# A change to a kernel

A Trainium2 kernel in Tile for eight cores. Each change is traced through the code before it is run; then its result is given, and at the end why.

## The inputs

From the reference program:

~~~python
kernel_name = 'mk_xattn_ffn_d1_seqx_r8_167d5c'
~~~

The reference program's inputs, by name, type and shape, before any split over the cores:

~~~text
x: bfloat16 [32, 128, 128]
ctx_1024: bfloat16 [32, 128, 128]
L0_xattn_Wq: bfloat16 [128, 128]
L0_xattn_bq: bfloat16 [128]
L0_xattn_Wk: bfloat16 [128, 128]
L0_xattn_bk: bfloat16 [128]
L0_xattn_Wv: bfloat16 [128, 128]
L0_xattn_bv: bfloat16 [128]
L0_xattn_Wo: bfloat16 [128, 128]
L0_xattn_bo: bfloat16 [128]
L0_ffn_w_g: bfloat16 [8, 128]
L0_ffn_c_fc: bfloat16 [8, 128, 512]
L0_ffn_c_proj: bfloat16 [8, 512, 128]
~~~

## The kernel

This version passes the check below. Lines that stand in the diff are not repeated here, as marked.

~~~python
import concourse.bass as bass
import concourse.tile as tile
from concourse import mybir
from concourse.masks import make_identity, make_upper_triangular
F32 = mybir.dt.float32
I32 = mybir.dt.int32
BF = mybir.dt.bfloat16
H = mybir.dt.float16
ALU = mybir.AluOpType
ACTF = mybir.ActivationFunctionType
AX = mybir.AxisListType
ET = mybir.EngineType
NB = 4
E = 8
CAP = 1280.0
GROUPS = [list(range(8))]
RSQ8 = 8.0 ** -0.5
DEN_MAX = 1e30
def input_shard_spec():
    ax = ("core_a", "core_b", "hbm")
    return {"x": (ax, None, None), "ctx_1024": (ax, None, None)}
def kernel(tc, ins, outs):
    nc = tc.nc
    V, S, G, T = nc.vector, nc.scalar, nc.gpsimd, nc.tensor
    out = outs[0][:]
# ... lines 26 to 31 stand in the diff
        ps = es.enter_context(tc.tile_pool(name="ps", bufs=1, space=bass.MemoryType.PSUM))
# ... lines 33 to 39 stand in the diff
        cr = ins["ctx_1024"].rearrange("b p c -> p b c")
        nc.sync.dma_start(out=x[:, 0:2, :], in_=xr[:, 0:2, :])
        nc.scalar.dma_start(out=ctx[:, 0:2, :], in_=cr[:, 0:2, :])
        wts = {}
        def ldw(n, eng):
            t = cst.tile([128, 128], BF, name="w" + n)
            eng.dma_start(out=t[:], in_=ins["L0_xattn_" + n])
# ... lines 47 to 60 stand in the diff
        wg = cst.tile([8, 128], BF, name="wg")
        nc.sync.dma_start(out=wg[:], in_=ins["L0_ffn_w_g"])
        wfc = cst.tile([128, E, 512], BF, name="wfc")
# ... lines 64 to 139 stand in the diff
        x1h = cst.tile([128, NB, 128], H, name="x1h")
# ... lines 141 to 225 stand in the diff
                T.matmul(out=pl[:, i * 8:i * 8 + 8], lhsT=tv[:, i, :], rhs=wgT[:], start=True, stop=True)
# ... lines 227 to 250 stand in the diff
                    o = pr[:, (2 * hb + i) * 16:(2 * hb + i) * 16 + 16]
# ... lines 252 to 257 stand in the diff
            S.activation(out=ex[:], in_=d[:], func=ACTF.Exp)
            p = wk.tile([128, NB, 2], F32, name="pp")
# ... lines 260 to 267 stand in the diff
            off = wk.tile([128, 16], F32, name="off")
            V.tensor_reduce(out=off[:], in_=pm[:], axis=AX.X, op=ALU.add)
# ... lines 270 to 342 stand in the diff
            for bb in range(2):
                G.affine_select(out=perm[:, i, bb, :], in_=perm[:, i, bb, :], pattern=[[-2, 128]],
                                compare_op=ALU.not_equal, fill=1.0, base=128 * bb - i, channel_multiplier=1)
        ltc = cst.tile([128, 8, 8], F32, name="ltc")
        G.memset(ltc[:], 1.0)
        G.affine_select(out=ltc[:], in_=ltc[:], pattern=[[1, 8], [-1, 8]], compare_op=ALU.is_gt, fill=0.0, base=0,
                        channel_multiplier=0)
# ... lines 350 to 378 stand in the diff
~~~

## The check

Each version is built for the chip and then run in the instruction-level simulator with its race detector on. The run must end, and the outputs must be finite and agree with the reference within bounds. A version can fail by a data race, a semaphore race, a deadlock, NaN or inf, wrong values, a read of memory that it has not written, or a refusal by the build. The simulator fills memory that was never written with NaN and refuses most reads of bytes that still belong to an earlier tile. Tile gives a tile its slot at its first write; tiles of one tag take their slots in the order in which the code first writes them, while other ready work may be reordered; a deadlock over slots is found when the kernel is built. The race detector takes semaphore waits and drains, with what follows from them, as order. Queue order serves between TensorE's matmuls and transposes, except in the row-tile case below; on another engine it does not order a compute instruction's write after an earlier compute instruction's read, whatever the distance. It also counts as data races, when nothing orders them, two engines on one PSUM bank and 32-partition quadrant, reads included; two matmuls from different row tiles of one tiling mode into one bank and quadrant; and two Pool instructions in which different Q7 cores both read or both write the same 16 partitions, the cores being counted from each operand's start partition. A wait on an engine's compute instruction covers its earlier compute instructions. Most reads of SBUF or PSUM bytes last written under another tensor's name are refused, padding included.

## Change 1, to the kernel above

~~~diff
--- before.py
+++ after.py
@@ -26,6 +26,7 @@
     ins = {k: v[:] for k, v in ins.items()}
     from contextlib import ExitStack
     with ExitStack() as es:
+        es.enter_context(tc.manual_schedule(engines={ET.PE, ET.Activation, ET.DVE, ET.Pool}))
         cst = es.enter_context(tc.tile_pool(name="cst", bufs=1))
         wk = es.enter_context(tc.tile_pool(name="wk", bufs=2))
         ffp = es.enter_context(tc.tile_pool(name="ffp", bufs=3))
@@ -33,7 +34,11 @@
         def big():
             return ps.tile([128, 1024], F32, tag="big", bufs=2, name="big")
         def sm(dt=F32, cols=512):
-            return ps.tile([128, cols], dt, tag="sm", bufs=3, name="sm")
+            return ps.tile([128, cols], dt, tag="sm", bufs=1, name="sm")
+        def yd_(dt=F32, cols=512):
+            return ps.tile([128, cols], dt, tag="yd", bufs=2, name="yd")
+        def acc_(dt=F32, cols=512):
+            return ps.tile([128, cols], dt, tag="acc", bufs=1, name="acc")
         x = cst.tile([128, NB, 128], BF, name="x")
         ctx = cst.tile([128, NB, 128], BF, name="ctx")
         xr = ins["x"].rearrange("b p c -> p b c")
@@ -47,14 +52,16 @@
             wts[n] = t
         ldw("Wk", nc.scalar)
         ldw("Wq", nc.sync)
-        nc.sync.dma_start(out=x[:, 2:4, :], in_=xr[:, 2:4, :])
-        nc.scalar.dma_start(out=ctx[:, 2:4, :], in_=cr[:, 2:4, :])
         bia = {}
-        for n in ("bk", "bq", "bv"):
+        def ldb(n):
             t = cst.tile([128, 1], BF, name="b" + n)
             nc.sync.dma_start(out=t[:], in_=ins["L0_xattn_" + n].rearrange("(p o) -> p o", o=1))
             bia[n] = t
+        ldb("bq")
+        nc.sync.dma_start(out=x[:, 2:4, :], in_=xr[:, 2:4, :])
+        nc.sync.dma_start(out=ctx[:, 2:4, :], in_=cr[:, 2:4, :])
         ldw("Wv", nc.sync)
+        ldb("bv")
         ldw("Wo", nc.sync)
         bo = cst.tile([128, 128], BF, name="bo")
         nc.sync.dma_start(out=bo[:], in_=ins["L0_xattn_bo"].partition_broadcast(128))
@@ -64,76 +71,82 @@
         wpj = cst.tile([128, E, 4, 128], BF, name="wpj")
         for e0 in (0, 4):
             nc.sync.dma_start(out=wfc[:, e0:e0 + 4, :], in_=ins["L0_ffn_c_fc"][e0:e0 + 4].rearrange("e c f -> c e f"))
-        for e0 in (0, 4):
             nc.sync.dma_start(
                 out=wpj[:, e0:e0 + 4, :, :],
                 in_=ins["L0_ffn_c_proj"][e0:e0 + 4].rearrange("e (p j) c -> p e j c", j=4),
             )
         identb = cst.tile([128, 128], BF, name="identb")
         make_identity(nc, identb[:])
+        mh = cst.tile([128, NB], F32, name="mh")
+        G.memset(mh[:], -0.5)
+        cmask = cst.tile([128, 4, 4, 4, 8], BF, name="cmask")
+        V.memset(cmask[:], 0.0)
+        for m in range(4):
+            V.memset(cmask[:, m, :, m, :], 1.0)
         ident = cst.tile([128, 128], H, name="ident")
         V.tensor_copy(out=ident[:], in_=identb[:])
-        mh = cst.tile([128, NB], F32, name="mh")
-        G.memset(mh[:], -0.5)
-        R = cst.tile([128, 32], F32, name="R")
-        V.tensor_reduce(out=R[:], in_=identb[:].rearrange("p (j m) -> p m j", j=4), axis=AX.X, op=ALU.add)
-        msk = cst.tile([128, 4], F32, name="msk")
-        V.tensor_reduce(out=msk[:], in_=R[:].rearrange("p (m d) -> p m d", m=4), axis=AX.X, op=ALU.add)
-        mskb = cst.tile([128, 4], BF, name="mskb")
-        V.tensor_copy(out=mskb[:], in_=msk[:])
-        vaug = cst.tile([128, NB, 16, 9], BF, name="vaug")
-        G.memset(vaug[:], 1.0)
-        def layernorm(src, nb, dst, tagp):
-            mv = wk.tile([128, nb, 2], F32, name=tagp + "mv")
-            for i in range(nb):
-                st = wk.tile([128, 6], F32, name=tagp + "st", tag=tagp + "st", bufs=2)
+        def flat(ap):
+            return ap.rearrange("p b t -> p (b t)")
+        def ln_stats(src, tag):
+            mv = cst.tile([128, 2, 2], F32, name=tag + "mv")
+            sts = []
+            for i in range(2):
+                st = cst.tile([128, 6], F32, name=f"{tag}st{i}")
                 V.bn_stats(out=st[:], in_=src[:, i, :])
-                V.bn_aggr(out=mv[:, i, :], in_=st[:])
-            rs = wk.tile([128, nb], F32, name=tagp + "rs")
+                sts.append(st)
+            for i in range(2):
+                V.bn_aggr(out=mv[:, i, :], in_=sts[i][:])
+            rs = cst.tile([128, 2], F32, name=tag + "rs")
             V.tensor_scalar_add(out=rs[:], in0=mv[:, :, 1], scalar1=1e-5)
-            G.tensor_tensor(out=rs[:], in0=rs[:], in1=mh[:, 0:nb], op=ALU.pow)
-            for i in range(nb):
+            G.tensor_tensor(out=rs[:], in0=rs[:], in1=mh[:, 0:2], op=ALU.pow)
+            return mv, rs
+        def ln_apply(src, dst, mv, rs):
+            for i in range(2):
                 V.tensor_scalar(out=dst[:, i, :], in0=src[:, i, :], scalar1=mv[:, i, 0:1], scalar2=rs[:, i:i + 1],
                                 op0=ALU.subtract, op1=ALU.mult)
-        def transposes(src, nb, dt):
-            pt = sm(dt, 1024)
-            for i in range(nb):
+        def transposes(pt, src, dt):
+            for i in range(2):
                 T.transpose(out=pt[:, i * 128:(i + 1) * 128], in_=src[:, i, :], identity=(identb if dt == BF else ident)[:])
-            return pt
         ctxT = cst.tile([128, NB, 128], BF, name="ctxT")
         xn = cst.tile([128, NB, 128], H, name="xn")
         xnT = cst.tile([128, NB, 128], H, name="xnT")
         Km = cst.tile([128, NB, 4, 128], H, name="Km")
         QT = cst.tile([128, NB, 128], H, name="QT")
-        bks = cst.tile([128, 4], F32, name="bks")
-        V.tensor_scalar(out=bks[:], in0=msk[:], scalar1=bia["bk"][:], scalar2=None, op0=ALU.mult)
-        def flat(ap):
-            return ap.rearrange("p b t -> p (b t)")
-        def qkv(hb):
-            bs = slice(2 * hb, 2 * hb + 2)
-            layernorm(x[:, bs, :], 2, xn[:, bs, :], "l1")
-            pt = transposes(ctx[:, bs, :], 2, BF)
-            S.activation(out=flat(ctxT[:, bs, :]), in_=pt[:, 0:256], func=ACTF.Copy)
-            pk = sm()
-            T.matmul(out=pk[:, 0:256], lhsT=wts["Wk"][:], rhs=flat(ctxT[:, bs, :]), start=True, stop=True)
-            pt2 = transposes(xn[:, bs, :], 2, H)
-            pkv = pk[:, 0:256].rearrange("p (b k) -> p b k", b=2)
+        Wkm = cst.tile([128, 4, 128], BF, name="Wkm")
+        vaug = cst.tile([128, NB, 16, 9], BF, name="vaug")
+        h0, h1 = slice(0, 2), slice(2, 4)
+        def kproj(b, copy):
+            pk = yd_()
             for m in range(4):
-                if m % 2 == 0:
-                    V.tensor_scalar(out=Km[:, bs, m, :], in0=pkv, scalar1=bia["bk"][:], scalar2=mskb[:, m:m + 1],
-                                    op0=ALU.add, op1=ALU.mult)
-                else:
-                    S.activation(out=Km[:, bs, m, :], in_=pkv, func=ACTF.Identity, bias=bks[:, m:m + 1],
-                                 scale=msk[:, m:m + 1])
-            V.tensor_copy(out=flat(xnT[:, bs, :]), in_=pt2[:, 0:256])
-            pq = sm()
+                T.matmul(out=pk[:, m * 128:(m + 1) * 128], lhsT=Wkm[:, m, :], rhs=ctxT[:, b, :], start=True, stop=True)
+            if copy == "act":
+                S.activation(out=Km[:, b].rearrange("p m k -> p (m k)"), in_=pk[:], func=ACTF.Copy)
+            else:
+                V.tensor_copy(out=Km[:, b].rearrange("p m k -> p (m k)"), in_=pk[:])
+        def qproj(bs):
+            pq = acc_()
             T.matmul(out=pq[:, 0:256], lhsT=wts["Wq"][:], rhs=flat(xnT[:, bs, :]), start=True, stop=True)
-            V.tensor_scalar(out=flat(QT[:, bs, :]), in0=pq[:, 0:256], scalar1=bia["bq"][:], scalar2=None, op0=ALU.add)
+            return pq
+        def vproj(bs):
             pv = sm()
             for i in range(2):
-                T.matmul(out=pv[:, i * 128:(i + 1) * 128], lhsT=ctxT[:, 2 * hb + i, :], rhs=wts["Wv"][:],
-                         start=True, stop=True)
+                T.matmul(out=pv[:, i * 128:(i + 1) * 128], lhsT=ctxT[:, bs.start + i, :], rhs=wts["Wv"][:], start=True, stop=True)
             V.tensor_copy(out=vaug[:, bs, :, 0:8], in_=pv[:, 0:256].rearrange("p (b h d) -> p b h d", b=2, h=16))
+        st0 = ln_stats(x[:, h0, :], "l10")
+        pt = sm(BF, 1024)
+        transposes(pt, ctx[:, h0, :], BF)
+        S.activation(out=flat(ctxT[:, h0, :]), in_=pt[:, 0:256], func=ACTF.Copy)
+        V.tensor_tensor(out=Wkm[:], in0=wts["Wk"][:].unsqueeze(1).to_broadcast([128, 4, 128]),
+                        in1=cmask[:].rearrange("p m j n d -> p m (j n d)"), op=ALU.mult)
+        kproj(0, "act")
+        kproj(1, "act")
+        ln_apply(x[:, h0, :], xn[:, h0, :], *st0)
+        ptx = sm(H, 1024)
+        transposes(ptx, xn[:, h0, :], H)
+        V.tensor_copy(out=flat(xnT[:, h0, :]), in_=ptx[:, 0:256])
+        pq = qproj(h0)
+        V.tensor_scalar(out=flat(QT[:, h0, :]), in0=pq[:, 0:256], scalar1=bia["bq"][:], scalar2=None, op0=ALU.add)
+        G.memset(vaug[:], 1.0)
         x1 = cst.tile([128, NB, 128], F32, name="x1")
         xn2 = cst.tile([128, NB, 128], H, name="xn2")
         xn2T = cst.tile([128, NB, 128], H, name="xn2T")
@@ -141,85 +154,108 @@
         lg = cst.tile([128, NB, E], F32, name="lg")
         t8 = cst.tile([128, NB, E], F32, name="t8")
         dn = cst.tile([128, NB, 16], F32, name="dn")
-        def finish_attention(b, Et, flagged):
-            av = sm()
-            avv = av[:, 0:144].rearrange("p (h d) -> p h d", h=16)
+        Ets = {}
+        def scores(b, jp):
+            if jp == 0:
+                Ets[b] = wk.tile([128, 16, 128], BF, name="Et")
+            s = big()
+            for m in range(4):
+                for j in (2 * jp, 2 * jp + 1):
+                    r = slice(32 * j, 32 * j + 32)
+                    T.matmul(out=s[:, (j % 2) * 512 + m * 128:(j % 2) * 512 + m * 128 + 128], lhsT=Km[r, b, m, :],
+                             rhs=QT[r, b, :], start=True, stop=True)
+            S.activation(out=Ets[b][:, 8 * jp:8 * jp + 8, :], in_=s[:].rearrange("p (h q) -> p h q", h=8),
+                         func=ACTF.Exp, scale=RSQ8)
+        cns, cTs = {}, {}
+        def av(b):
+            a = yd_()
+            avv = a[:, 0:144].rearrange("p (h d) -> p h d", h=16)
+            for h in range(16):
+                T.matmul(out=avv[:, h, :], lhsT=Ets[b][:, h, :], rhs=vaug[:, b, h, :], start=True, stop=True)
+            ri = wk.tile([128, 16], F32, name="ri")
+            V.reciprocal(out=ri[:], in_=avv[:, :, 8])
+            cn = wk.tile([128, 128], H, name="cn")
+            cns[b] = cn
+            V.tensor_tensor(out=cn[:].rearrange("p (h d) -> p h d", h=16), in0=avv[:, :, 0:8],
+                            in1=ri[:].unsqueeze(2).to_broadcast([128, 16, 8]), op=ALU.mult)
+            V.tensor_tensor(out=dn[:, b, :], in0=avv[:, :, 8], in1=ri[:], op=ALU.max)
+        def ctr(b):
+            ct = sm(H, 1024)
+            T.transpose(out=ct[:, 0:128], in_=cns[b][:], identity=ident[:])
+            cT = wk.tile([128, 128], H, name="cT")
+            cTs[b] = cT
+            V.tensor_scalar(out=cT[:], in0=ct[:, 0:128], scalar1=bia["bv"][:], scalar2=None, op0=ALU.add)
+        def wo_(b):
+            po = sm()
+            T.matmul(out=po[:, 0:128], lhsT=cTs[b][:], rhs=wts["Wo"][:], start=True, stop=True)
+            V.tensor_tensor(out=x1[:, b, :], in0=po[:, 0:128], in1=xb[:, b, :], op=ALU.add)
+        def slow_attention(b):
+            Et = wk.tile([128, 16, 128], BF, name="EtS", bufs=1)
+            NM = wk.tile([128, 4, 32], H, name="NM", bufs=1)
+            V.memset(NM[:], 0.0)
+            for j in range(4):
+                s = acc_()
+                r = slice(32 * j, 32 * j + 32)
+                T.matmul(out=s[:], lhsT=QT[r, b, :], rhs=Km[r, b, :, :].rearrange("p m k -> p (m k)"), start=True, stop=True)
+                V.tensor_reduce(out=NM[:, j, 0:4], in_=s[:].rearrange("p (m k) -> p m k", m=4), axis=AX.X, op=ALU.max,
+                                negate=True)
+            mt = acc_(H, 1024)
+            T.transpose(out=mt[:, 0:128], in_=NM[:].rearrange("p j m -> p (j m)"), identity=ident[:])
+            mT = wk.tile([128, 128], H, name="mT", bufs=1)
+            V.tensor_copy(out=mT[:], in_=mt[:, 0:128])
+            for j in range(4):
+                s = acc_()
+                r = slice(32 * j, 32 * j + 32)
+                for m in range(4):
+                    o = s[:, m * 128:m * 128 + 128]
+                    T.matmul(out=o, lhsT=Km[r, b, m, :], rhs=QT[r, b, :], start=True, stop=False)
+                    T.matmul(out=o, lhsT=sel[r, m, :], rhs=mT[r, :], start=False, stop=True)
+                S.activation(out=Et[:, 4 * j:4 * j + 4, :], in_=s[:].rearrange("p (h q) -> p h q", h=4), func=ACTF.Exp, scale=RSQ8)
+            a = acc_()
+            avv = a[:, 0:144].rearrange("p (h d) -> p h d", h=16)
             for h in range(16):
                 T.matmul(out=avv[:, h, :], lhsT=Et[:, h, :], rhs=vaug[:, b, h, :], start=True, stop=True)
-            ri = wk.tile([128, 16], F32, name="ri")
+            ri = wk.tile([128, 16], F32, name="riS", bufs=1)
             V.reciprocal(out=ri[:], in_=avv[:, :, 8])
-            if flagged:
-                V.tensor_tensor(out=dn[:, b, :], in0=avv[:, :, 8], in1=ri[:], op=ALU.max)
-            cn = wk.tile([128, 128], H, name="cn")
+            cn = wk.tile([128, 128], H, name="cnS", bufs=1)
             V.tensor_tensor(out=cn[:].rearrange("p (h d) -> p h d", h=16), in0=avv[:, :, 0:8],
                             in1=ri[:].unsqueeze(2).to_broadcast([128, 16, 8]), op=ALU.mult)
-            ct = sm(H, 1024)
+            ct = acc_(H, 1024)
             T.transpose(out=ct[:, 0:128], in_=cn[:], identity=ident[:])
-            cT = wk.tile([128, 128], H, name="cT")
+            cT = wk.tile([128, 128], H, name="cTS", bufs=1)
             V.tensor_scalar(out=cT[:], in0=ct[:, 0:128], scalar1=bia["bv"][:], scalar2=None, op0=ALU.add)
-            po = sm()
+            po = acc_()
             T.matmul(out=po[:, 0:128], lhsT=cT[:], rhs=wts["Wo"][:], start=True, stop=True)
             V.tensor_tensor(out=x1[:, b, :], in0=po[:, 0:128], in1=xb[:, b, :], op=ALU.add)
-        def fast_scores(b):
-            Et = wk.tile([128, 16, 128], BF, name="Et")
-            for jp in range(2):
-                s = big()
-                for m in range(4):
-                    for j in (2 * jp, 2 * jp + 1):
-                        r = slice(32 * j, 32 * j + 32)
-                        T.matmul(out=s[:, (j % 2) * 512 + m * 128:(j % 2) * 512 + m * 128 + 128], lhsT=Km[r, b, m, :],
-                                 rhs=QT[r, b, :], start=True, stop=True)
-                S.activation(out=Et[:, 8 * jp:8 * jp + 8, :], in_=s[:].rearrange("p (h q) -> p h q", h=8),
-                             func=ACTF.Exp, scale=RSQ8)
-            return Et
-        def slow_attention(b):
-            Et = wk.tile([128, 16, 128], BF, name="Et")
-            NM = wk.tile([128, 4, 32], H, name="NM")
-            V.memset(NM[:], 0.0)
-            for jp in range(2):
-                s = big()
-                for j in (2 * jp, 2 * jp + 1):
-                    r = slice(32 * j, 32 * j + 32)
-                    T.matmul(out=s[:, (j % 2) * 512:(j % 2) * 512 + 512], lhsT=QT[r, b, :],
-                             rhs=Km[r, b, :, :].rearrange("p m k -> p (m k)"), start=True, stop=True)
-                V.tensor_reduce(out=NM[:, 2 * jp:2 * jp + 2, 0:4], in_=s[:].rearrange("p (j m k) -> p j m k", j=2, m=4),
-                                axis=AX.X, op=ALU.max, negate=True)
-            mt = sm(H, 1024)
-            T.transpose(out=mt[:, 0:128], in_=NM[:].rearrange("p j m -> p (j m)"), identity=ident[:])
-            mT = wk.tile([128, 128], H, name="mT")
-            V.tensor_copy(out=mT[:], in_=mt[:, 0:128])
-            for jp in range(2):
-                s = big()
-                for m in range(4):
-                    for j in (2 * jp, 2 * jp + 1):
-                        r = slice(32 * j, 32 * j + 32)
-                        o = s[:, (j % 2) * 512 + m * 128:(j % 2) * 512 + m * 128 + 128]
-                        T.matmul(out=o, lhsT=Km[r, b, m, :], rhs=QT[r, b, :], start=True, stop=False)
-                        T.matmul(out=o, lhsT=sel[r, m, :], rhs=mT[r, :], start=False, stop=True)
-                S.activation(out=Et[:, 8 * jp:8 * jp + 8, :], in_=s[:].rearrange("p (h q) -> p h q", h=8),
-                             func=ACTF.Exp, scale=RSQ8)
-            finish_attention(b, Et, False)
-        def fallback(bs):
-            b0, n = bs[0], len(bs)
+        flags = {}
+        def flag(hb):
             mx = wk.tile([128, 1], F32, name="mx")
-            V.tensor_reduce(out=mx[:], in_=dn[:, b0:b0 + n, :], axis=AX.XY, op=ALU.max)
+            V.tensor_reduce(out=mx[:], in_=dn[:, 2 * hb:2 * hb + 2, :], axis=AX.XY, op=ALU.max)
             fl = wk.tile([128, 1], H, name="fl")
             V.tensor_scalar(out=fl[:], in0=mx[:], scalar1=DEN_MAX, scalar2=None, op0=ALU.is_gt)
-            pf = sm()
+            pf = acc_()
             T.matmul(out=pf[:, 0:1], lhsT=ones[:], rhs=fl[:], start=True, stop=True)
             fi = wk.tile([128, 1], I32, name="fi")
+            flags[hb] = fi
             V.tensor_copy(out=fi[:], in_=pf[:, 0:1])
-            val = nc.values_load(fi[0:1, 0:1], engines=(ET.PE, ET.DVE, ET.Activation), min_val=0, max_val=128,
+        def fallback(hb):
+            val = nc.values_load(flags[hb][0:1, 0:1], engines=(ET.PE, ET.DVE, ET.Activation), min_val=0, max_val=128,
                                  skip_runtime_bounds_check_because="a count of at most 128 partitions, only compared")
             with tc.If(val > 0):
-                for b in bs:
+                for b in (2 * hb, 2 * hb + 1):
                     slow_attention(b)
-        def mid(hb):
+        def mid_ln(hb):
             bs = slice(2 * hb, 2 * hb + 2)
-            layernorm(x1[:, bs, :], 2, xn2[:, bs, :], "l2")
+            st = ln_stats(x1[:, bs, :], f"l2{hb}")
             G.tensor_copy(out=x1h[:, bs, :], in_=x1[:, bs, :])
-            pt = transposes(xn2[:, bs, :], 2, H)
+            ln_apply(x1[:, bs, :], xn2[:, bs, :], *st)
+        def mid_tr(hb):
+            bs = slice(2 * hb, 2 * hb + 2)
+            pt = sm(H, 1024)
+            transposes(pt, xn2[:, bs, :], H)
             V.tensor_copy(out=flat(xn2T[:, bs, :]), in_=pt[:, 0:256])
+        def mid_lg(hb):
+            bs = slice(2 * hb, 2 * hb + 2)
             pl = sm()
             tv = flat(xn2T[:, bs, :]).rearrange("p (t i) -> p i t", i=2)
             for i in range(2):
@@ -227,24 +263,26 @@
             V.tensor_copy(out=lg[:, bs, :].rearrange("p b e -> p (b e)"), in_=pl[:, 0:16])
             for i in range(2):
                 V.max(out=t8[:, 2 * hb + i, :], in_=lg[:, 2 * hb + i, :])
+            V.tensor_tensor(out=oh[:, bs, 0, :], in0=lg[:, bs, :], in1=t8[:, bs, 0:1].to_broadcast([128, 2, E]), op=ALU.is_equal)
+            ge = wk.tile([128, 2, E], H, name="ge")
+            V.tensor_tensor(out=ge[:], in0=lg[:, bs, :], in1=t8[:, bs, 1:2].to_broadcast([128, 2, E]), op=ALU.is_ge)
+            V.tensor_tensor(out=oh[:, bs, 1, :], in0=ge[:], in1=oh[:, bs, 0, :], op=ALU.subtract)
         oh = cst.tile([128, NB, 2, E], H, name="oh")
         w = cst.tile([128, NB, E], F32, name="w")
-        def route():
-            V.tensor_tensor(out=oh[:, :, 0, :], in0=lg[:], in1=t8[:, :, 0:1].to_broadcast([128, NB, E]), op=ALU.is_equal)
-            ge = wk.tile([128, NB, E], H, name="ge")
-            V.tensor_tensor(out=ge[:], in0=lg[:], in1=t8[:, :, 1:2].to_broadcast([128, NB, E]), op=ALU.is_ge)
-            V.tensor_tensor(out=oh[:, :, 1, :], in0=ge[:], in1=oh[:, :, 0, :], op=ALU.subtract)
-            ohf = [oh[:, t].rearrange("p k e -> p (k e)") for t in range(NB)]
+        ohf = [oh[:, t].rearrange("p k e -> p (k e)") for t in range(NB)]
+        ec = cst.tile([128, 8, 16], F32, name="ec")
+        rt = {}
+        def counts():
             pc = sm()
             for t in range(NB):
                 T.matmul(out=pc[:, 0:16], lhsT=ones[:], rhs=ohf[t], start=(t == 0), stop=(t == NB - 1))
             cnt = cst.tile([128, 16], F32, name="cnt")
             V.tensor_copy(out=cnt[:], in_=pc[:, 0:16])
-            ec = cst.tile([128, 8, 16], F32, name="ec")
             with tc.collective(replica_groups=GROUPS, shared_outs=[ec[:]], sems=1) as cc:
                 (recv,) = cc.sems
                 inc = cc.remote_dma_broadcast_einops(ec[:], cnt[:], remote_sem=recv, repeat="R p f -> S p R f")
                 cc.wait_inc(recv, inc, acquire=[ec[:]])
+        def local_route():
             pr = sm()
             for hb in range(2):
                 for i in range(2):
@@ -252,6 +290,8 @@
                     mats = [(ones, t) for t in range(2 * hb)] + [(ut, 2 * hb), (ut if i else us, 2 * hb + 1)]
                     for n, (l, t) in enumerate(mats):
                         T.matmul(out=o, lhsT=l[:], rhs=ohf[t], start=(n == 0), stop=(n == len(mats) - 1))
+            rk = cst.tile([128, NB, 16], F32, name="rk")
+            V.tensor_copy(out=rk[:].rearrange("p b k -> p (b k)"), in_=pr[:, 0:64])
             d = wk.tile([128, NB], F32, name="dd")
             V.tensor_tensor(out=d[:], in0=t8[:, :, 1], in1=t8[:, :, 0], op=ALU.subtract)
             ex = wk.tile([128, NB], F32, name="ex")
@@ -260,8 +300,11 @@
             V.tensor_scalar(out=d[:], in0=ex[:], scalar1=1.0, scalar2=None, op0=ALU.add)
             V.reciprocal(out=p[:, :, 0], in_=d[:])
             V.tensor_tensor(out=p[:, :, 1], in0=ex[:], in1=p[:, :, 0], op=ALU.mult)
-            wo = wk.tile([128, NB, 2, E], F32, name="wo")
+            wo = cst.tile([128, NB, 2, E], F32, name="wo")
             V.tensor_tensor(out=wo[:], in0=oh[:], in1=p[:].unsqueeze(3).to_broadcast([128, NB, 2, E]), op=ALU.mult)
+            rt.update(rk=rk, wo=wo)
+        def global_route():
+            rk, wo = rt["rk"], rt["wo"]
             pm = wk.tile([128, 16, 8], F32, name="pm")
             V.tensor_tensor(out=pm[:], in0=ec[:].rearrange("p r k -> p k r"), in1=lt[:].unsqueeze(1).to_broadcast([128, 16, 8]),
                             op=ALU.mult)
@@ -270,73 +313,105 @@
             tot = wk.tile([128, 8], F32, name="tot")
             V.tensor_reduce(out=tot[:], in_=ec[:, :, 0:8].rearrange("p r k -> p k r"), axis=AX.X, op=ALU.add)
             V.tensor_tensor(out=off[:, 8:16], in0=off[:, 8:16], in1=tot[:], op=ALU.add)
-            rk = wk.tile([128, NB, 16], F32, name="rk")
-            V.tensor_tensor(out=rk[:], in0=pr[:, 0:64].rearrange("p (b k) -> p b k", b=NB),
-                            in1=off[:].unsqueeze(1).to_broadcast([128, NB, 16]), op=ALU.add)
+            V.tensor_tensor(out=rk[:], in0=rk[:], in1=off[:].unsqueeze(1).to_broadcast([128, NB, 16]), op=ALU.add)
             V.scalar_tensor_tensor(out=rk[:], in0=rk[:], scalar=CAP, in1=wo[:].rearrange("p b k e -> p b (k e)"),
                                    op0=ALU.is_le, op1=ALU.mult)
             V.tensor_tensor(out=w[:], in0=rk[:, :, 0:8], in1=rk[:, :, 8:16], op=ALU.add)
-        A = [[None] * E for _ in range(2)]
+        A, rs_ = {}, {}
         def up(hb, e):
             h = big()
             for j in range(4):
                 T.matmul(out=h[:, j * 256:(j + 1) * 256], lhsT=wfc[:, e, j::4], rhs=flat(xn2T[:, 2 * hb:2 * hb + 2, :]),
                          start=True, stop=True)
             r = ffp.tile([128, 1024], BF, name="r")
+            rs_[hb, e] = r
             S.activation(out=r[:], in_=h[:], func=ACTF.Relu)
+        def sq(hb, e, eng):
             a = cst.tile([128, 4, 256], BF, name=f"A{hb}{e}")
-            A[hb][e] = a
-            eng = G if e % 4 == 3 else V
-            eng.tensor_tensor(out=a[:].rearrange("p j t -> p (j t)"), in0=r[:], in1=r[:], op=ALU.mult)
-        accs = [None, None]
-        yds = {}
+            A[hb, e] = a
+            eng.tensor_tensor(out=a[:].rearrange("p j t -> p (j t)"), in0=rs_[hb, e][:], in1=rs_[hb, e][:], op=ALU.mult)
+        accs, yds, scs = {}, {}, {}
         def down(hb, e):
             if e % 2 == 0:
-                yds[hb] = sm()
-            yd = yds[hb]
+                yds[hb, e // 2] = yd_()
+            yd = yds[hb, e // 2]
             for i in range(2):
                 c0 = ((e % 2) * 2 + i) * 128
                 for j in range(4):
-                    T.matmul(out=yd[:, c0:c0 + 128], lhsT=A[hb][e][:, j, i::2], rhs=wpj[:, e, j, :],
+                    T.matmul(out=yd[:, c0:c0 + 128], lhsT=A[hb, e][:, j, i::2], rhs=wpj[:, e, j, :],
                              start=(j == 0), stop=(j == 3))
-            if e % 2 == 0:
-                return
+        def scale(hb, q):
             bs = slice(2 * hb, 2 * hb + 2)
             sc = ffp.tile([128, 2, 2, 128], BF, name="sc")
-            V.tensor_tensor(out=sc[:], in0=yd[:].rearrange("p (e b c) -> p e b c", e=2, b=2),
-                            in1=w[:, bs, e - 1:e + 1].rearrange("p b e -> p e b").unsqueeze(3).to_broadcast([128, 2, 2, 128]),
+            scs[hb, q] = sc
+            V.tensor_tensor(out=sc[:], in0=yds[hb, q][:].rearrange("p (e b c) -> p e b c", e=2, b=2),
+                            in1=w[:, bs, 2 * q:2 * q + 2].rearrange("p b e -> p e b").unsqueeze(3).to_broadcast([128, 2, 2, 128]),
                             op=ALU.mult)
-            if e == 1:
-                acc = ps.tile([128, 256], F32, tag="acc", bufs=1, name="acc")
-                accs[hb] = acc
-                for i in range(2):
-                    for bb in range(2):
-                        T.matmul(out=acc[:, i * 128:(i + 1) * 128], lhsT=perm[:, i, bb, :], rhs=x1h[:, 2 * hb + bb, :],
-                                 start=(i == 0 and bb == 0), stop=False, skip_group_check=True)
-            for q in range(2):
-                T.matmul(out=accs[hb][:], lhsT=identb[:], rhs=sc[:, q].rearrange("p b c -> p (b c)"),
-                         start=False, stop=(e == E - 1 and q == 1), skip_group_check=True)
+        def acc_init(hb):
+            accs[hb] = acc = acc_()
+            for i in range(2):
+                for bb in range(2):
+                    T.matmul(out=acc[:, i * 128:(i + 1) * 128], lhsT=perm[:, i, bb, :], rhs=x1h[:, 2 * hb + bb, :],
+                             start=(i == 0 and bb == 0), stop=False, skip_group_check=True)
+        def accum(hb, q):
+            for z in range(2):
+                T.matmul(out=accs[hb][:, 0:256], lhsT=identb[:], rhs=scs[hb, q][:, z].rearrange("p b c -> p (b c)"),
+                         start=False, stop=(q == 3 and z == 1), skip_group_check=True)
         every = [cst.tile([128, 8, 256], BF, name=f"every{hb}") for hb in range(2)]
         outv = out.rearrange("b s c -> (b s) c").rearrange("(r h p i) c -> h p r (i c)", r=8, h=2, i=2)
         def emit(hb):
             mine = cst.tile([128, 256], BF, name=f"mine{hb}")
-            S.activation(out=mine[:], in_=accs[hb][:], func=ACTF.Copy)
+            S.activation(out=mine[:], in_=accs[hb][:, 0:256], func=ACTF.Copy)
             with tc.collective(replica_groups=GROUPS, shared_outs=[every[hb][:]], sems=1) as cc:
                 (recv,) = cc.sems
                 inc = cc.remote_dma_broadcast_einops(every[hb][:], mine[:], remote_sem=recv, repeat="R p f -> S p R f")
                 cc.wait_inc(recv, inc, acquire=[every[hb][:]])
             nc.sync.dma_start(out=outv[hb], in_=every[hb][:])
-        qkv(0)
+        scores(0, 0)
+        scores(0, 1)
+        st1 = ln_stats(x[:, h1, :], "l11")
+        vproj(h0)
+        pt = sm(BF, 1024)
+        transposes(pt, ctx[:, h1, :], BF)
+        V.tensor_copy(out=flat(ctxT[:, h1, :]), in_=pt[:, 0:256])
+        ln_apply(x[:, h1, :], xn[:, h1, :], *st1)
+        xb = cst.tile([128, NB, 128], F32, name="xb")
+        G.tensor_tensor(out=xb[:], in0=x[:], in1=bo[:].unsqueeze(1).to_broadcast([128, NB, 128]), op=ALU.add)
+        ones = cst.tile([128, 128], H, name="ones")
+        G.memset(ones[:], 1.0)
+        scores(1, 0)
+        kproj(2, "dve")
+        ptx = sm(H, 1024)
+        transposes(ptx, xn[:, h1, :], H)
+        V.tensor_copy(out=flat(xnT[:, h1, :]), in_=ptx[:, 0:256])
+        scores(1, 1)
+        pq = qproj(h1)
+        V.tensor_scalar(out=flat(QT[:, h1, :]), in0=pq[:, 0:256], scalar1=bia["bq"][:], scalar2=None, op0=ALU.add)
+        av(0)
+        scores(2, 0)
+        ctr(0)
+        kproj(3, "dve")
+        vproj(h1)
+        scores(2, 1)
+        wo_(0)
+        av(1)
+        scores(3, 0)
+        ctr(1)
+        pw = acc_(BF, 1024)
+        T.transpose(out=pw[:, 0:8], in_=wg[:], identity=identb[0:8, 0:8])
+        wgT = cst.tile([128, 8], H, name="wgT")
+        V.tensor_copy(out=wgT[:], in_=pw[:, 0:8])
+        R = cst.tile([128, 32], F32, name="R")
+        V.tensor_reduce(out=R[:], in_=identb[:].rearrange("p (j m) -> p m j", j=4), axis=AX.X, op=ALU.add)
+        flag(0)
+        scores(3, 1)
+        wo_(1)
         ut = cst.tile([128, 128], H, name="ut")
         make_upper_triangular(nc, ut[:], val=1.0, diag=True)
         us = cst.tile([128, 128], H, name="us")
         make_upper_triangular(nc, us[:], val=1.0, diag=False)
-        ones = cst.tile([128, 128], H, name="ones")
-        G.memset(ones[:], 1.0)
         sel = cst.tile([128, 4, 128], H, name="sel")
         G.tensor_copy(out=sel[:], in_=R[:, 0:4].unsqueeze(2).to_broadcast([128, 4, 128]))
-        xb = cst.tile([128, NB, 128], F32, name="xb")
-        G.tensor_tensor(out=xb[:], in0=x[:], in1=bo[:].unsqueeze(1).to_broadcast([128, NB, 128]), op=ALU.add)
         perm = cst.tile([128, 2, 2, 128], H, name="perm")
         G.memset(perm[:], 0.0)
         for i in range(2):
@@ -350,29 +425,89 @@
         pid = nc.gpsimd.partition_id()
         lt = cst.tile([128, 8], F32, name="lt")
         G.tensor_copy(out=lt[:], in_=ltc[:, bass.ds(pid, 1), :].rearrange("p o r -> p (o r)"))
-        e0 = fast_scores(0)
-        qkv(1)
-        pw = sm(BF, 1024)
-        T.transpose(out=pw[:, 0:8], in_=wg[:], identity=identb[0:8, 0:8])
-        wgT = cst.tile([128, 8], H, name="wgT")
-        V.tensor_copy(out=wgT[:], in_=pw[:, 0:8])
-        e1 = fast_scores(1)
-        finish_attention(0, e0, True)
-        e2 = fast_scores(2)
-        finish_attention(1, e1, True)
-        e3 = fast_scores(3)
-        finish_attention(2, e2, True)
-        finish_attention(3, e3, True)
-        fallback([0, 1, 2, 3])
-        mid(0)
-        mid(1)
-        route()
-        for e in range(E):
-            up(0, e)
-        for e in range(E):
-            down(0, e)
-            up(1, e)
+        av(2)
+        fallback(0)
+        mid_ln(0)
+        ctr(2)
+        av(3)
+        mid_tr(0)
+        up(0, 0)
+        wo_(2)
+        up(0, 1)
+        ctr(3)
+        mid_lg(0)
+        flag(1)
+        wo_(3)
+        sq(0, 0, V)
+        up(0, 2)
+        sq(0, 1, G)
+        down(0, 0)
+        fallback(1)
+        mid_ln(1)
+        up(0, 3)
+        sq(0, 2, V)
+        down(0, 1)
+        mid_tr(1)
+        mid_lg(1)
+        counts()
+        sq(0, 3, V)
+        up(0, 4)
+        down(0, 2)
+        sq(0, 4, G)
+        local_route()
+        up(0, 5)
+        down(0, 3)
+        acc_init(0)
+        sq(0, 5, V)
+        up(0, 6)
+        sq(0, 6, V)
+        up(0, 7)
+        sq(0, 7, V)
+        up(1, 0)
+        sq(1, 0, G)
+        global_route()
+        scale(0, 0)
+        accum(0, 0)
+        scale(0, 1)
+        down(0, 4)
+        down(0, 5)
+        accum(0, 1)
+        up(1, 1)
+        scale(0, 2)
+        sq(1, 1, V)
+        down(0, 6)
+        down(0, 7)
+        accum(0, 2)
+        up(1, 2)
+        scale(0, 3)
+        sq(1, 2, V)
+        down(1, 0)
+        accum(0, 3)
+        down(1, 1)
+        up(1, 3)
         emit(0)
-        for e in range(E):
-            down(1, e)
+        sq(1, 3, V)
+        acc_init(1)
+        scale(1, 0)
+        up(1, 4)
+        accum(1, 0)
+        sq(1, 4, G)
+        down(1, 2)
+        down(1, 3)
+        scale(1, 1)
+        up(1, 5)
+        sq(1, 5, V)
+        accum(1, 1)
+        up(1, 6)
+        sq(1, 6, V)
+        down(1, 4)
+        down(1, 5)
+        scale(1, 2)
+        up(1, 7)
+        sq(1, 7, V)
+        accum(1, 2)
+        down(1, 6)
+        down(1, 7)
+        scale(1, 3)
+        accum(1, 3)
         emit(1)
~~~

### Trace

1. Hunks in order.
- Adds `tc.manual_schedule` for PE, Activation, DVE, Pool.
- PSUM tags: `sm` 3→1 slot; new `yd` (2), `acc` (1, now 512 columns).
- Loads reordered; `bk` dropped.
- `wfc`/`wpj` loads merged in one loop; `cmask`, `Wkm`, `ln_stats`, `kproj`, `qproj`, `vproj`; first half issued inline.
- Attention split into `scores`, `av`, `ctr`, `wo_`; `slow_attention` moved onto `acc_`; `flag` and `fallback` per half.
- One-hots move into `mid_lg`; `route` splits into three.
- `rk` copied out of `pr`; `wo` goes to `cst`.
- FFN split into `up`, `sq`, `down`, `scale`, `acc_init`, `accum`; new issue order.
- Hand-written sequence to `emit(1)`.

2. PSUM space. `big` is 4096 bytes, 2 banks × 2 slots = 4 banks. `sm` 1, `yd` 2, `acc` 1. Total 8 of 8. `sm(H, 1024)` and `acc_(BF, 1024)` are 2048 bytes, one bank each. It fits.

3. K values. `cmask[:, m, :, m, :] = 1` marks column c = 32j + 8n + d where n = m. `Wkm[:, m, :]` keeps those columns of Wk, so `pk` rows outside head m are 0. The old `msk[p, m]` was 1 where (p mod 32)//8 = m, the same pattern. Does dropping `bk` matter? It adds q·bk to every key of one query, and the division by `avv[:, :, 8]` cancels it. `kproj` writes all 512 columns before `pk[:]` is read.

4. Slots in the attention part, taken in program order.
- `sm`: each `pt`, `ptx`, `pv`, `ct`, `po`, `pl`, `pc`, `pr` has its reader in the lines directly after its write. `pr` is now released by the copy into `rk`.
- `yd`: `pk` and `a` are read inside their own function.
- `Et` (2 slots): Et0, Et1, `av(0)`, Et2, `av(1)`, Et3. Each reader precedes the reuse.
- `cn`: `ctr(0)` before `av(2)`, `ctr(1)` before `av(3)`. `cT`: `wo_(0)` before `ctr(2)`, `wo_(1)` before `ctr(3)`.
- `acc`: `pq`, `pq`, `pw`, `pf`, each evacuated at once.
No write waits on a later reader here.

5. Slots in the FFN part.
- `r` (3 slots): r00, r01, `sq(0,0)`, r02, `sq(0,1)`, r03, `sq(0,2)`, `sq(0,3)`; never more than two live.
- `yd`: y00 at `down(0,0)`, after `av(3)` and its DVE reads; y01 at `down(0,2)`. Both stay live to `scale(0,0)` and `scale(0,1)`. y02 at `down(0,4)` follows both; y03 at `down(0,6)` takes y01's slot; y10 at `down(1,0)` follows `scale(0,2)` and `scale(0,3)`; y13 follows `scale(1,2)`.
- `fallback(1)` runs while y00 is live. `slow_attention` uses only `acc_`, which is free after `flag(1)` copies `pf`; `acc_init(0)` comes later.
- `acc_init(1)` follows the copy in `emit(0)`.
- `sc` (3 slots): `scale(0,3)` follows `accum(0,0)`.
The sequence holds no slot cycle. The lines of `manual_schedule` are left out, so what it does to Tile's waits is not guessed.

6. Writers before first reads. `xb` precedes `wo_(0)`; `ones` precedes `flag(0)`; `R` precedes `sel`, and `sel` precedes `fallback(0)`; `vaug` is memset before `vproj(h0)`; `vproj(h1)` precedes `av(2)`; `kproj(3)` precedes `scores(3,0)`; QT for h1 precedes `scores(2,0)`; `wgT` precedes `mid_lg(0)`; `oh` is allocated before `mid_lg` is called; `w` precedes `scale(0,0)`; `flag(0)` reads `dn[:, 0:2]` after `av(1)`; `flag(1)` follows `av(3)`. `accum` and `emit` touch only columns 0:256 of the 512-wide `acc`, the columns `acc_init` writes.

7. Written-bits. y00's expert-0 groups finish in `down(0,0)`; `down(0,1)` clears bits only and writes columns 256:512. The `acc` group: `start` on (i=0, bb=0) clears the bank; i=1, bb=0 overwrites on clear bits, later matmuls add. No other start lands in that bank before `emit`. In the slow path each pair start/stop closes before the next m. Values hold.

8. Row tiles sharing a bank. The Trainium skill, page "PSUM — Partial Sum Buffer", states that matmuls from different row tiles must not write one bank at the same time and that software has to order them.
- In `scores`, jp=0: j=0 (rows 0:32) writes columns 0:512, the first bank; j=1 (rows 32:64) writes 512:1024, the second. jp=1 takes the other `big` slot. `scores(1,0)` reuses slot one after the Exp that read it, and j=0 again goes to the first bank.
- Alternation check: s(0,0) slot A, s(0,1) B, s(1,0) A, s(1,1) B. Each reuse waits for the release by the Activation, which waited on the matmuls.
- In the slow path, j=0..3 now write the single `acc` bank from four row tiles. Is j=1 ordered after j=0? Each j calls `acc_()` anew; with one slot the write waits for the release of the previous `s`, which depends on `V.tensor_reduce(... in_=s[:])` or `S.activation(... in_=s[:])`, and those wait on the matmuls. That semaphore chain closes it. Both matmuls of a pair use the same `r`.

9. Two engines on one bank. `avv` is read by three DVE instructions only. `Km` is evacuated by a single engine per `pk`. `yd` is read by DVE after both `down` calls; PE does not write that tile afterwards.

10. Pool neighbours. `G.tensor_copy(out=sel...)`, the `xb` add, `sq(..., G)` and the `pow` all start at partition 0 over 128 partitions, so each Q7 core stays on its own 16. `G.tensor_copy(out=x1h...)` reads `x1` beside DVE reads in SBUF, which is no hazard. `rk` is updated in place on DVE; the order there is a tracked tile dependency.

11. Conditional blocks. `flags[0]` is read by `values_load` after `av(2)`; `fi` has 2 slots and two uses. Two `If` blocks now trace `EtS`, `NM`, `mT` with one slot each, four tiles per tag, each read before the next is written. `x1[:, b]` is rewritten inside the block after `wo_(b)` in program order. Live `Et`, `cn`, y00 tiles cross the blocks under tags the blocks never request.

12. The collective in `counts()` waits for `ec` from all cores. Each core's `cnt` depends only on local work issued before it, so the wait can be met; `global_route` reads `ec` after the acquire.

13. Weighing. No slot cycle, unwritten read, wrong index or overflow follows from the printed lines. The riskiest new access is the four row tiles writing one bank in `slow_attention`, closed by `s = acc_()` inside the j loop. What remains is the unprinted handling of `manual_schedule` with `If` blocks and live tiles. A pass is forecast.

Verdict before the run: it passes the check (chance of passing: 62 in 100).

### Result

The version passed the check.

## Why change 1 passed

A near version deadlocked:

~~~text
concourse.bass_interp.DeadlockException: Deadlock detected!
Tile Et_471 (needed by I-470, BassTileConditionalBlock from kernel.py::236) is waiting for a slot of tag 'Et' (without tag= or offset=, a tile's tag is its name) of pool 'wk' (bufs=2); only 1 of that tag's slots is held (by Et_368), but this control-flow block can't start until as many are free as its body uses.
If the tiles on a line above must be live at the same time, raise bufs= for their tag or give some of them another tag.
Core 0, ins I-631, InstBNStats from kernel.py::95 deadlocked waiting for instruction I-549, InstTensorTensor from kernel.py::192 to complete in instruction I-631
[cut]
~~~

From that version to this one (the hunks that bear on the fault; 2 others are left out):

~~~diff
--- before.py
+++ after.py
@@ -192,32 +191,41 @@
             V.tensor_tensor(out=x1[:, b, :], in0=po[:, 0:128], in1=xb[:, b, :], op=ALU.add)
         def slow_attention(b):
-            Ets[b] = Et = wk.tile([128, 16, 128], BF, name="Et")
-            NM = wk.tile([128, 4, 32], H, name="NM")
+            Et = wk.tile([128, 16, 128], BF, name="EtS", bufs=1)
+            NM = wk.tile([128, 4, 32], H, name="NM", bufs=1)
             V.memset(NM[:], 0.0)
-            for jp in range(2):
-                s = big()
-                for j in (2 * jp, 2 * jp + 1):
-                    r = slice(32 * j, 32 * j + 32)
-                    T.matmul(out=s[:, (j % 2) * 512:(j % 2) * 512 + 512], lhsT=QT[r, b, :],
-                             rhs=Km[r, b, :, :].rearrange("p m k -> p (m k)"), start=True, stop=True)
-                V.tensor_reduce(out=NM[:, 2 * jp:2 * jp + 2, 0:4], in_=s[:].rearrange("p (j m k) -> p j m k", j=2, m=4),
-                                axis=AX.X, op=ALU.max, negate=True)
-            mt = sm(H, 1024)
+            for j in range(4):
+                s = acc_()
+                r = slice(32 * j, 32 * j + 32)
+                T.matmul(out=s[:], lhsT=QT[r, b, :], rhs=Km[r, b, :, :].rearrange("p m k -> p (m k)"), start=True, stop=True)
+                V.tensor_reduce(out=NM[:, j, 0:4], in_=s[:].rearrange("p (m k) -> p m k", m=4), axis=AX.X, op=ALU.max,
+                                negate=True)
+            mt = acc_(H, 1024)
             T.transpose(out=mt[:, 0:128], in_=NM[:].rearrange("p j m -> p (j m)"), identity=ident[:])
-            mT = wk.tile([128, 128], H, name="mT")
+            mT = wk.tile([128, 128], H, name="mT", bufs=1)
             V.tensor_copy(out=mT[:], in_=mt[:, 0:128])
-            for jp in range(2):
-                s = big()
+            for j in range(4):
+                s = acc_()
+                r = slice(32 * j, 32 * j + 32)
                 for m in range(4):
-                    for j in (2 * jp, 2 * jp + 1):
-                        r = slice(32 * j, 32 * j + 32)
-                        o = s[:, (j % 2) * 512 + m * 128:(j % 2) * 512 + m * 128 + 128]
-                        T.matmul(out=o, lhsT=Km[r, b, m, :], rhs=QT[r, b, :], start=True, stop=False)
-                        T.matmul(out=o, lhsT=sel[r, m, :], rhs=mT[r, :], start=False, stop=True)
-                S.activation(out=Et[:, 8 * jp:8 * jp + 8, :], in_=s[:].rearrange("p (h q) -> p h q", h=8),
-                             func=ACTF.Exp, scale=RSQ8)
-            av(b, False)
-            ctr(b)
-            wo_(b)
+                    o = s[:, m * 128:m * 128 + 128]
+                    T.matmul(out=o, lhsT=Km[r, b, m, :], rhs=QT[r, b, :], start=True, stop=False)
+                    T.matmul(out=o, lhsT=sel[r, m, :], rhs=mT[r, :], start=False, stop=True)
+                S.activation(out=Et[:, 4 * j:4 * j + 4, :], in_=s[:].rearrange("p (h q) -> p h q", h=4), func=ACTF.Exp, scale=RSQ8)
+            a = acc_()
+            avv = a[:, 0:144].rearrange("p (h d) -> p h d", h=16)
+            for h in range(16):
+                T.matmul(out=avv[:, h, :], lhsT=Et[:, h, :], rhs=vaug[:, b, h, :], start=True, stop=True)
+            ri = wk.tile([128, 16], F32, name="riS", bufs=1)
+            V.reciprocal(out=ri[:], in_=avv[:, :, 8])
+            cn = wk.tile([128, 128], H, name="cnS", bufs=1)
+            V.tensor_tensor(out=cn[:].rearrange("p (h d) -> p h d", h=16), in0=avv[:, :, 0:8],
+                            in1=ri[:].unsqueeze(2).to_broadcast([128, 16, 8]), op=ALU.mult)
+            ct = acc_(H, 1024)
+            T.transpose(out=ct[:, 0:128], in_=cn[:], identity=ident[:])
+            cT = wk.tile([128, 128], H, name="cTS", bufs=1)
+            V.tensor_scalar(out=cT[:], in0=ct[:, 0:128], scalar1=bia["bv"][:], scalar2=None, op0=ALU.add)
+            po = acc_()
+            T.matmul(out=po[:, 0:128], lhsT=cT[:], rhs=wts["Wo"][:], start=True, stop=True)
+            V.tensor_tensor(out=x1[:, b, :], in0=po[:, 0:128], in1=xb[:, b, :], op=ALU.add)
         flags = {}
         def flag(hb):
~~~

The place most open to failure is the pair of `with tc.If(val > 0):` blocks, which now sit in the middle of pipelined work. The deciding rule comes from the message: a control-flow block cannot start until as many slots of a tag are free as its body uses.

At `fallback(0)`, `Ets[3]` is live. `scores(3, 0)` and `scores(3, 1)` write it before the block, and its reader `av(3)` is issued after the block. The near version's `slow_attention` took `wk.tile([128, 16, 128], BF, name="Et")` once for each of two batches, from a tag with `bufs=2`. One slot was held by Et_368, likely `Ets[3]`, so the block I-470 waited for a release that lies behind it. The waiting `InstBNStats` is likely `mid_ln(0)`, which reads the `x1` that the block rewrites. Tile found this while building, so no program existed.

`name="EtS", bufs=1` keeps this version right: no tile outside the blocks holds that tag. `cnS` and `acc_()` do the same for `cns[2]`, live across `fallback(0)`, and `yds[0, 0]`, live across `fallback(1)`; those two clashes alone are not run. The `acc` slot is free because `flag` copies `pf` out before each block. In the starting kernel `finish_attention(3, e3, True)` came before the single `fallback`, so no `Et` tile was live there.

On a chip. No chip run of this version is shown, and a pass in the simulator leaves that open.

The trace in hindsight. Step 11 decided it: live `Et`, `cn` and y00 tiles cross the blocks under tags that the blocks do not request, and step 5 showed `acc` free. Its count of "four tiles per tag" holds as the sum over both blocks: each block traces two batches, so `EtS`, `NM` and `mT` get two tiles per block. The result settles the doubt of steps 5 and 13, which rested on unprinted behaviour of `manual_schedule` with `If` blocks: the build and the simulator run both finish. Step 12 is false in saying that the collective in `counts()` waits for `ec`: `cc.wait_inc` here only declares the count and holds no engine, and the later reads of `ec` in `global_route` wait for it. Whether the slow path of step 8 executed is not shown.

To carry over. When a `tc.If` block moves into the middle of pipelined work, list the tiles written before it and read after it, and check for each tag the body allocates that the free slots cover what the body uses. A tag shared with a tile whose reader comes after the block can deadlock the build.
